# A change to a kernel

A Trainium2 kernel in raw Bass for eight cores. Each change is traced through the code before it is run; then its result is given, and at the end why.

## The inputs

From the reference program:

~~~python
kernel_name = 'mk_prb_d2_jaxref_1024_593dd6'
~~~

The reference program's inputs, by name, type and shape, before any split over the cores:

~~~text
L0_attn_x: float32 [8, 2048, 1024]
L0_attn_conv_w: float32 [1024, 1, 4]
L0_attn_conv_b: float32 [1024]
L0_attn_in_proj_w: float32 [320, 1024]
L0_attn_in_proj_b: float32 [320]
L0_attn_A_log: float32 [64]
L0_attn_out_proj_w: float32 [1024, 64]
L0_attn_out_proj_b: float32 [1024]
L0_ffn_gate_w: float32 [8, 1024]
L0_ffn_gate_bias: float32 [8]
L0_ffn_w1: float32 [8, 1024, 1024]
L0_ffn_w3: float32 [8, 1024, 1024]
L0_ffn_w2: float32 [8, 1024, 1024]
L0_ffn_sw1: float32 [2048, 1024]
L0_ffn_sw3: float32 [2048, 1024]
L0_ffn_sw2: float32 [1024, 2048]
L1_attn_Wq: float32 [1024, 1024]
L1_attn_Wk: float32 [1024, 1024]
L1_attn_Wv: float32 [1024, 1024]
L1_attn_Wo: float32 [1024, 1024]
L1_ffn_router_w: float32 [8, 1024]
L1_ffn_w1: float32 [8, 4096, 1024]
L1_ffn_b1: float32 [8, 4096]
L1_ffn_w2: float32 [8, 1024, 4096]
L1_ffn_b2: float32 [8, 1024]
~~~

## The kernel

This version passes the check below. Parts that the changes do not touch are left out, as marked.

~~~python
import numpy as np
import itertools
from contextlib import ExitStack
import concourse.bass as bass
import concourse.mybir as mybir
from concourse.bass_utils import run_bass_kernel_spmd
F32 = mybir.dt.float32
BF16 = mybir.dt.bfloat16
I32 = mybir.dt.int32
U32 = mybir.dt.uint32
AF = mybir.ActivationFunctionType
ALU = mybir.AluOpType
AX = mybir.AxisListType
D = 1024
T = 2048
# ... lines 16 to 21 left out
CW = 512
NCH = T // CW
NTT = T // 128
# ... lines 25 to 27 left out
NBLK = T // 64
NQ = NTT * NBLK
VG = 256
TS = 256
NTILE = 23
NFT = F1 // 128
NCK = 16
CKE = 128 * 4096
# ... lines 36 to 42 stand in the diff
PD = 3 * DS
class Sig:
    def __init__(self, h):
        self.h = h
# ... lines 47 to 57 left out
        for _ in g:
            raise AssertionError("a part has more steps than were counted")
def build():
    nc = bass.Bass("TRN2", target_bir_lowering=False)
    def ext(name, shape):
        return nc.dram_tensor(name, shape, F32, kind="ExternalInput").ap()
# ... lines 64 to 81 left out
    d_wo = ext("wo", [D, D])
    d_lw = [ext(f"l1w{i}", [NE * CKE]) for i in range(NCK)]
# ... lines 84 to 92 stand in the diff
            return ctx.enter_context(nc.sbuf_tensor(name, shape, dt))
        def ps(name, shape, dt, ctx):
            return ctx.enter_context(nc.psum_tensor(name, shape, dt))
        def sig(name):
            return Sig(top.enter_context(nc.semaphore(name)))
        xn = sb("xn", [128, KT * T], BF16)
# ... lines 99 to 101 left out
        rowi = sb("rowi", [128, 128], BF16)
        coli = sb("coli", [128, 128], BF16)
# ... lines 104 to 107 left out
        thr = sb("thr", [128, NE], F32)
# ... lines 109 to 114 stand in the diff
        negE = sb("negE", [128, NBLK * 64], BF16)
        eps_ln = sb("eps_ln", [128, 1], F32)
        qscale = sb("qscale", [128, 1], F32)
        def xnv(k, c):
            return xn[:, k * T + c * CW: k * T + (c + 1) * CW]
# ... lines 120 to 127 stand in the diff
                self.tef = sb(f"{name}_tef", [128, NTILE], F32)
                self.logits, self.exp_in, self.exp_out, self.chosen_ok, self.ranks, self.placed, self.gates = (
                    sig(f"{name}_{n}") for n in ("lg", "xi", "xo", "ch", "rk", "pl", "gk"))
# ... lines 131 to 199 left out
            def place(self, v, rk, only_new):
# ... lines 201 to 212 left out
                v.tensor_reduce(ap(self.nt8, 0, (1, NE), (1, 1)), ap(self.cmp8, 0, (NE, NE), (1, NE)),
                                axis=AX.X, op=ALU.add)
# ... lines 215 to 222 left out
                v.tensor_reduce(ap(self.tef, 0, (1, NTILE), (1, 1)), ap(self.cmpt, 0, (NE, NTILE), (1, NE)),
                                axis=AX.X, op=ALU.add)
# ... lines 225 to 233 left out
                if only_new:
                    v.memset(self.new[:, 0:1], 1.0)
                    v.tensor_tensor(self.new[:, 1:NTILE], self.tef[:, 1:NTILE], self.tef[:, 0:NTILE - 1], ALU.not_equal)
                    v.tensor_scalar(self.cmpt[:, 0:NTILE], self.tef[:], float(CKE), float(-NE * CKE), ALU.mult, ALU.add)
# ... lines 238 to 240 left out
                    v.tensor_scalar(self.te[:], self.cmpt[:, 0:NTILE], float(NE * CKE), None, ALU.add)
                else:
# ... lines 243 to 263 stand in the diff
        with nc.Block("init", no_gpsimd_drain=True) as blk, \
                nc.sbuf_tensor("blkx_tmp", [128, NBLK * 64], BF16) as blkx, \
                nc.sbuf_tensor("rmod_tmp", [128, 1], BF16) as rmod:
            @blk.sync
            def _(s):
                s.dma_start(out=gbias_tok[:], in_=d_gbias).then_inc(s_ldb.h, 16)
                s.dma_start(out=b1_sb[:], in_=d_b1).then_inc(s_b1.h, 16)
            @blk.gpsimd
            def _(g):
                g.iota(rowi[:, :], [[0, 128]], channel_multiplier=1,
                       allow_small_or_imprecise_dtypes=True)
                g.iota(coli[:, :], [[1, 128]], channel_multiplier=0,
                       allow_small_or_imprecise_dtypes=True)
                g.iota(blkx[:, :], [[1, NBLK], [0, 64]], channel_multiplier=0,
                       allow_small_or_imprecise_dtypes=True)
                g.drain().then_inc(s_iota.h, 1)
                for dst, src in [(gatew_b, d_gatew), (routerw_b, d_routerw)]:
                    g.dma_start(out=dst[:].rearrange("p (k m) -> p k m", k=KT),
                                in_=src.rearrange("(k p) m -> p k m", p=128)).then_inc(s_ldg.h, 16)
                g.dma_start(out=b2_sb[:], in_=d_b2).then_inc(s_ldg.h, 16)
            @blk.vector
            def _(v):
                v.memset(ones[:], 1.0)
                v.memset(eps_ln[:], EPS_LN)
                v.memset(qscale[:], 0.125)
                v.wait_ge(s_iota.h, 1)
                v.tensor_tensor(ustr[:], rowi[:], coli[:], ALU.is_lt)
                v.tensor_scalar(thr[:], coli[:, 0:NE], float(TS), 0.5, ALU.mult, ALU.add)
# ... lines 292 to 298 stand in the diff
                                blkx[:], ALU.is_equal)
                v.drain()
                v.tensor_scalar(negE[:], negE[:], -1.0, None, ALU.mult)
        s_ldw, s_wm, s_taps, s_cb, s_cbe, s_z, s_zero = (
            sig(n) for n in ("s_ldw", "s_wm", "s_taps", "s_cb", "s_cbe", "s_z", "s_zero"))
        x_ld = [sig(f"x_ld{i}") for i in range(3)]
        x_st = [sig(f"x_st{i}") for i in range(3)]
        ln_v, ln_s, ln_n, ln_t, ln_e = (sig(n) for n in ("ln_v", "ln_s", "ln_n", "ln_t", "ln_e"))
        ip_mm, ip_ev, ss_a, ss_v, ss_y = (sig(n) for n in ("ip_mm", "ip_ev", "ss_a", "ss_v", "ss_y"))
        sh_h, sh_s, sh_m, sd_mm, sd_ev = (sig(n) for n in ("sh_h", "sh_s", "sh_m", "sd_mm", "sd_ev"))
# ... lines 309 to 321 left out
        def stage_front():
            with ExitStack() as ctx, nc.Block("l0front", no_gpsimd_drain=True) as blk:
                r0.tables(ctx)
                hs = sb("hs", [128, 16 * D], BF16, ctx)
                sup = [sb(f"sup{i}", [128, 4096], BF16, ctx) for i in range(2)]
                taps = sb("taps", [128, DCONV * KT * PD], BF16, ctx)
                xt = [sb(f"xt{i}", [128, D], F32, ctx) for i in range(3)]
# ... lines 329 to 350 left out
                zsrc = hs[:, 12 * D:14 * D]
# ... lines 352 to 356 left out
                @blk.sync
                def _(s):
                    s.dma_start(out=inpw.rearrange("p (k m) -> p k m", k=KT),
                                in_=d_inpw.rearrange("(k p) m -> p k m", p=128)).then_inc(s_ldw.h, 16)
# ... lines 361 to 366 stand in the diff
                        s.dma_start(out=xt[tt % 3][:], in_=d_x[tt * 128:(tt + 1) * 128, :]).then_inc(x_ld[tt % 3].h, 16)
# ... lines 368 to 373 stand in the diff
                            n = NTT + i
                            if i >= 3:
                                s.wait_ge(x_st[n % 3].h, 16 * (i // 3))
                            s.dma_start(out=xt[n % 3][:], in_=d_x[i * 128:(i + 1) * 128, :]).then_inc(x_ld[n % 3].h, 16)
# ... lines 378 to 385 left out
                def _(g):
# ... lines 387 to 396 left out
                    g.wait_ge(r0.placed.h, 1)
                    for n in range(4):
                        for i in range(8):
                            r0.scatter(g, (n * 8 + i) // NTT, (n * 8 + i) % NTT)
                        chunk_in(g, 2 + n)
                    g.wait_ge(s_sc.h, 16 * 2 * NTT)
# ... lines 403 to 408 stand in the diff
                @blk.tensor
                def _(t):
# ... lines 411 to 432 left out
                    mm.then_inc(r0.logits.h, 1)
# ... lines 434 to 450 left out
                    t.wait_ge(r0.chosen_ok.h, 1)
                    t.wait_ge(s_cbe.h, 1)
                    t.matmul(P[3][:, 0:NC8], ustr[:], r0.chosen[:], start=True, stop=True)
                    t.matmul(P[3][:, NC8:2 * NC8], ones[:], r0.chosen[:], start=True, stop=True).then_inc(r0.ranks.h, 1)
                    for h in range(2):
# ... lines 456 to 470 left out
                        t.wait_ge(r0.placed.h, 1)
# ... lines 472 to 559 left out
                def _(s):
                    s.wait_ge(s_ldw.h, 16 * 5)
                    s.activation(asml[:, 0:1], alog[:], AF.Exp).then_inc(ss_a.h, 1)
                    for i in range(NTT + 1):
                        if i < NTT:
                            s.wait_ge(ln_v.h, i + 1)
                            s.activation(rs[i % 2][:], mv[i % 2][:, 1:2], AF.Sqrt, bias=eps_ln[:]).then_inc(ln_s.h, 1)
                        if i >= 1:
                            tt = i - 1
                            s.wait_ge(ln_t.h, tt + 1)
                            s.activation(xn[:].rearrange("p (k t) -> p k t", k=KT)[:, :, tt * 128:(tt + 1) * 128],
                                         P[tt % 2][:].bitcast(BF16).rearrange("p (k t) -> p k t", k=KT),
                                         AF.Copy).then_inc(ln_e.h, 1)
                    s.wait_ge(r0.exp_in.h, 1)
                    s.activation(r0.l[:], r0.l[:], AF.Exp).then_inc(r0.exp_out.h, 1)
                    for _ in weave(up_act(s, 0), 32, ssm_act(s), 4 * NCH):
                        pass
                    for _ in up_act(s, 1):
                        pass
                @blk.vector
                def _(v):
                    v.memset(zsrc, 0.0).then_inc(s_z.h, 1)
# ... lines 582 to 636 left out
                    for c in range(NCH):
                        for m, (dst, mw) in enumerate(((dc, 128), (bb, DS))):
                            n = 2 * c + m
                            v.wait_ge(ip_mm.h, n + 1)
                            v.tensor_scalar(dst[:, c * CW:(c + 1) * CW], P[4 + n % 4][0:mw, :], pb[0:mw, 2 + m:3 + m], None,
                                            ALU.add)
                            if c == NCH - 1:
                                v.drain()
                                v.tensor_copy(dst[:, T - 1:T], pb[0:mw, m:m + 1])
                            v.drain().then_inc(ip_ev.h, 1)
                    r0.place(v, P[3], True)
                    v.wait_ge(s_zero.h, 16 * NTILE)
                    for h in range(2):
                        if h == 0:
                            for _ in weave(up_dve(v, 0), 32, ssm_dve(v), 4 * NCH):
                                pass
# ... lines 653 to 655 left out
                        for i in range(NTT // 2):
                            tt = h * (NTT // 2) + i
                            x = xt[(NTT + tt) % 3]
# ... lines 659 to 661 left out
                            for dh in range(2):
                                v.tensor_add(x[:, dh * CW:(dh + 1) * CW], x[:, dh * CW:(dh + 1) * CW], P[2 * (tt % 2) + dh][:])
                            v.drain().then_inc(sd_ev.h, 1)
        e_t, e_te, e_h, e_s, e_m, e_y, e_ye = (
# ... lines 666 to 672 stand in the diff
                xgr = [sb(f"e_xgr{i}", [128, 2 * D], BF16, ctx) for i in range(2)]
# ... lines 674 to 680 stand in the diff
                @blk.gpsimd
                def _(g):
                    def weights_in(i):
                        with g.register(f"l0_tile{i}") as r:
                            g.reg_load(r, r0.te[0:1, i:i + 1])
                            at = g.snap(r, donate=True, min_val=0, max_val=(NE - 1) * CKE)
                            for ck in range(NCK0):
                                if i and ck < 4:
                                    g.wait_ge(e_h.h, (i - 1) * NFT0 + 2 * (ck + 1))
                                elif i:
# ... lines 691 to 700 stand in the diff
                    def slots_in(i):
                        if i >= 2:
                            s.wait_ge(e_t.h, 2 * (i - 1))
                        s.dma_start(out=xgr[i % 2][:].rearrange("p (r d) -> p r d", r=2),
# ... lines 705 to 721 stand in the diff
                        t.wait_ge(e_x[i % 2].h, 16 * (i // 2 + 1))
                        for z in range(2):
                            if 2 * i + z:
                                t.wait_ge(e_te.h, 2 * i + z)
                            for k4 in range(4):
                                for sh in range(2):
                                    mm = t.transpose(TB[:, k4 * TS + sh * 128: k4 * TS + (sh + 1) * 128],
# ... lines 729 to 732 left out
                    for i in range(NTILE):
# ... lines 734 to 747 left out
                        for dh in range(2):
                            t.wait_ge(e_l[4 + dh].h, 16 * (i + 1))
                            if i:
                                t.wait_ge(e_ye.h, (i - 1) * 4 + 2 * dh + 2)
# ... lines 752 to 759 left out
                def _(s):
                    for n in range(NTILE * NFT0):
                        s.wait_ge(e_h.h, n + 1)
                        if n >= 2:
                            s.wait_ge(e_m.h, n - 1)
                        s.activation(sil[n % 2][:], H[n % 3][:, 0:TS], AF.Silu).then_inc(e_s.h, 1)
                @blk.vector
                def _(v):
                    def turn(i):
                        for z in range(2):
# ... lines 770 to 775 stand in the diff
                            v.wait_ge(e_s.h, n + 1)
                            v.wait_ge(e_h.h, n + 1)
                            v.tensor_mul(hT[:, ft * TS:(ft + 1) * TS], sil[n % 2][:], H[n % 3][:, TS:2 * TS]).then_inc(e_m.h, 1)
                        if i + 1 < NTILE:
                            turn(i + 1)
# ... lines 781 to 793 stand in the diff
        aw_k = [sig(f"aw_k{i}") for i in range(2)]
        def stage_mid(wv_s, wq_s, wk_s):
# ... lines 796 to 802 stand in the diff
                TB = [ps(f"m_tb{i}", [128, D], BF16, ctx) for i in range(2)]
                LG = ps("m_lg", [128, NC8], F32, ctx)
# ... lines 805 to 832 stand in the diff
                                in_=d_wq[:, 0:128].rearrange("(k p) m -> p k m", p=128)).then_inc(aw_q[0].h, 16)
                    g.dma_start(out=wk_s[0][:].rearrange("p (k m) -> p k m", k=KT),
                                in_=d_wk[:, 0:128].rearrange("(k p) m -> p k m", p=128)).then_inc(aw_k[0].h, 16)
                @blk.tensor
                def _(t):
                    for i in range(NTT + 1):
                        if i < NTT:
                            t.wait_ge(md_n.h, i + 1)
# ... lines 841 to 852 left out
                    mm.then_inc(r1.logits.h, 1)
                    t.wait_ge(r1.chosen_ok.h, 1)
                    t.matmul(RK[:, 0:NC8], ustr[:], r1.chosen[:], start=True, stop=True)
                    t.matmul(RK[:, NC8:2 * NC8], ones[:], r1.chosen[:], start=True, stop=True).then_inc(r1.ranks.h, 1)
                    t.wait_ge(r1.gates.h, 1)
# ... lines 858 to 863 left out
                def _(s):
                    xn3 = xn[:].rearrange("p (k t) -> p k t", k=KT)
                    for i in range(NTT + 1):
                        if i < NTT:
                            s.wait_ge(md_v.h, i + 1)
                            s.activation(rs[i % 2][:], mv[i % 2][:, 1:2], AF.Sqrt, bias=eps_ln[:]).then_inc(md_s.h, 1)
                        if i >= 1:
                            tt = i - 1
                            s.wait_ge(md_t.h, tt + 1)
                            s.activation(xn3[:, :, tt * 128:(tt + 1) * 128],
                                         TB[tt % 2][:].rearrange("p (k t) -> p k t", k=KT), AF.Copy).then_inc(md_e.h, 1)
                    s.wait_ge(r1.exp_in.h, 1)
                    s.activation(r1.g[:, NTT:2 * NTT], r1.g[:, NTT:2 * NTT], AF.Exp).then_inc(r1.exp_out.h, 1)
                    for h in range(2):
                        s.wait_ge(md_gt.h, h + 1)
                        s.activation(gt[:, h * D:(h + 1) * D], TB[h][0:NE, :], AF.Copy).then_inc(md_gte.h, 1)
                @blk.vector
                def _(v):
                    for i in range(NTT + 1):
# ... lines 883 to 893 stand in the diff
                            v.bn_aggr(mv[i % 2][:], st[:].rearrange("p (c s) -> p c s", s=6))
                            v.drain().then_inc(md_v.h, 1)
                        if i >= 1:
# ... lines 897 to 902 left out
                            v.drain().then_inc(md_n.h, 1)
# ... lines 904 to 906 left out
        qk_mm, qk_ev, vp_mm, vp_ev, st_mm, st_es, st_sg, bt_v, bt_s, bt_tr, bt_cp = (
            sig(n) for n in ("qk_mm", "qk_ev", "vp_mm", "vp_ev", "st_mm", "st_es", "st_sg", "bt_v", "bt_s",
                             "bt_tr", "bt_cp"))
        at_s, at_p, at_o, at_oc = (sig(n) for n in ("at_s", "at_p", "at_o", "at_oc"))
        o_st = [sig(f"o_st{i}") for i in range(NCH)]
        o_ld = sig("o_ld")
        f_x, f_t, f_te, f_h, f_g, f_w, f_ye = (
            sig(n) for n in ("f_x", "f_t", "f_te", "f_h", "f_g", "f_w", "f_ye"))
# ... lines 915 to 921 stand in the diff
            first = {}
# ... lines 923 to 939 left out
            n_up, n_tr, n_dn = [], [0], []
# ... lines 941 to 962 left out
            with ExitStack() as ctx, nc.Block("layer1", no_gpsimd_drain=True) as blk:
                o_pair = sb("o_pair", [128, T], BF16, ctx)
                pt_e = [sb(f"pt_e{i}", [128, CW], BF16, ctx) for i in range(3)]
                pt_o = [sb(f"pt_o{i}", [128, CW], BF16, ctx) for i in range(3)]
                es = [sb(f"es{i}", [128, CW], F32, ctx) for i in range(NES)]
                mu = [sb(f"mu{i}", [128, NQ], F32, ctx) for i in range(2)]
                sg = [sb(f"sg{i}", [128, NQ], F32, ctx) for i in range(2)]
# ... lines 970 to 983 stand in the diff
                NU = NTT * NCH
# ... lines 985 to 1066 left out
                def prep_act(s, u):
                    bank = itertools.count(first[u])
                    def stats(par, j0, j1):
                        for j in range(j0, j1):
                            e_ = (u * 2 + par) * NU + j
                            s.wait_ge(st_mm.h, e_ + 1)
                            if e_ >= NES:
                                s.wait_ge(st_sg.h, e_ - NES + 1)
                            s.activation(es[e_ % NES][:], PB[next(bank) % 2][:], AF.Exp).then_inc(st_es.h, 1)
# ... lines 1076 to 1079 left out
                    def turn_sums(z):
# ... lines 1081 to 1083 left out
                        for c in range(NCH):
                            s.wait_ge(bt_tr.h, z * NCH + c + 1)
                            s.activation(btr2[uz % 2][r:r + NBLK, c * CW:(c + 1) * CW], PB[next(bank) % 2][0:NBLK, :],
                                         AF.Copy).then_inc(bt_cp.h, 1)
# ... lines 1088 to 1094 left out
                    if u % 2 == 0:
                        if u >= 4:
                            s.wait_ge(at_o.h, (u - 2) * NCH * NTT)
                        for tt in range(NTT):
                            s.wait_ge(vp_mm.h, (u // 2) * NTT + tt + 1)
                            s.activation(v_t[(u // 2) % 2][:, tt * VG:(tt + 1) * VG], PB[next(bank) % 2][:, 0:VG],
                                         AF.Copy).then_inc(vp_ev.h, 1)
# ... lines 1102 to 1105 left out
                    for c in range(NCH):
                        if u and c == NCH - 1:
                            logs(2 * u - 1)
                        for z, dst in enumerate((q2[u % 2], k2[u % 2])):
                            s.wait_ge(qk_mm.h, u * 2 * NCH + c * 2 + z + 1)
                            if z == 0:
                                s.activation(dst[:, c * CW:(c + 1) * CW], PB[next(bank) % 2][:], AF.Copy,
                                             scale=qscale[:]).then_inc(qk_ev.h, 1)
                            else:
                                s.activation(dst[:, c * CW:(c + 1) * CW], PB[next(bank) % 2][:],
                                             AF.Copy).then_inc(qk_ev.h, 1)
# ... lines 1117 to 1126 left out
                def prep_dve(v, u):
                    def stats(par, j0, j1):
                        z = u * 2 + par
                        for j in range(j0, j1):
# ... lines 1131 to 1134 left out
                            v.tensor_reduce(bass.AP(sg[par], j * 8, [[NQ, 128], [1, 8], [1, 1]]), src,
                                            axis=AX.X, op=ALU.add).then_inc(st_sg.h, 1)
# ... lines 1137 to 1214 left out
                def out_act(s, u):
                    for qc in range(NCH):
# ... lines 1217 to 1225 left out
                        if u == NPAIR - 1:
                            s.activation(xn[:, u * T + qc * CW: u * T + (qc + 1) * CW], OB[:], AF.Copy).then_inc(at_oc.h, 1)
                        else:
                            if u:
                                s.wait_ge(o_st[qc].h, 16 * u)
                            s.activation(o_pair[:, qc * CW:(qc + 1) * CW], OB[:], AF.Copy).then_inc(at_oc.h, 1)
# ... lines 1232 to 1320 left out
                def ffn_act(s):
                    yield
                    s.wait_ge(f_b.h, 1)
                    for i in range(NTILE):
                        for m in range(16):
                            n = n_up[i] + m
                            s.wait_ge(f_h.h, i * 16 + m + 1)
                            for f2 in range(2):
                                ft = 2 * m + f2
                                a = s.activation(hT[:, ft * TS:(ft + 1) * TS], FB[n % 3][:, f2 * TS:(f2 + 1) * TS], AF.Gelu,
# ... lines 1331 to 1334 left out
                        for dh in range(2):
                            for fg in range(4):
# ... lines 1337 to 1347 stand in the diff
                        for z in range(2):
                            n = n_tr[i] + z
                            v.wait_ge(f_t.h, 2 * i + z + 1)
                            v.tensor_copy(xgT[:, z * 4 * TS:(z + 1) * 4 * TS], FB[n % 3][:].bitcast(BF16)).then_inc(f_te.h, 1)
# ... lines 1352 to 1366 left out
                def ffn_pool(g):
# ... lines 1368 to 1386 left out
                    for i in range(NTILE):
                        for k in range(8):
                            chunk_in(i * NCK + k + NRING)
                        yield
# ... lines 1391 to 1403 stand in the diff
                LEAD = 40
                @blk.sync
                def _(s):
                    def slots_in(i):
                        if i:
                            s.wait_ge(f_t.h, 2 * i)
                        s.dma_start(out=xgr[:].rearrange("p (r d) -> p r d", r=2),
                                    in_=d_xg[i * TS:(i + 1) * TS, :].rearrange("(r p) d -> p r d", p=128)
                                    ).then_inc(f_x.h, 16)
                    for i in range(2):
# ... lines 1414 to 1419 stand in the diff
                            at = s.snap(r, donate=True, min_val=0, max_val=(NE - 1) * CKE)
                            for ck in PRECAST:
# ... lines 1422 to 1424 left out
                                s.dma_start(out=ring[c % NRING],
                                            in_=d_lwb[ck][bass.ds(at, CKE)].rearrange("(p f) -> p f", p=128)
                                            ).then_inc(f_l[c % NRING].h, 16)
                                if ck == PRECAST[-1] and i + 1 < NTILE:
                                    slots_in(i + 1)
                @blk.gpsimd
                def _(g):
# ... lines 1432 to 1437 stand in the diff
                def _(t):
                    for _ in weave(attention(prep_pe, out_pe, t), N_ATT, ffn_pe(t), N_FFN, LEAD):
                        pass
                @blk.scalar
                def _(s):
                    for _ in weave(attention(prep_act, out_act, s), N_ATT, ffn_act(s), N_FFN, LEAD):
                        pass
                @blk.vector
                def _(v):
                    v.memset(msk[:], 1.0)
                    v.drain()
                    v.memset(bass.AP(msk, 0, [[NQ, 128], [NBLK, NTT], [1, 1]]), 0.0)
                    v.wait_ge(s_b1.h, 16)
                    tmp = hT[:].bitcast(F32)[:, 0:NTILE * NFT]
                    for e in range(NE):
                        by_tile = bass.AP(r1.tef, 0, [[NTILE, 128], [1, NTILE], [0, NFT]])
                        row = bass.AP(b1_sb, e * NFT, [[NE * NFT, 128], [0, NTILE], [1, NFT]])
                        dst = b1t[:] if e == 0 else tmp
                        v.scalar_tensor_tensor(dst.rearrange("p (i f) -> p i f", f=NFT), by_tile, float(e), row,
                                               ALU.is_equal, ALU.mult)
                        v.drain()
                        if e:
                            v.tensor_add(b1t[:], b1t[:], tmp)
                            v.drain()
# ... lines 1462 to 1476 stand in the diff
                                s.wait_ge(c_o[tt % 3].h, 16 * (tt // 3))
                            s.dma_start(out=xr[tt % 3][:], in_=d_x1[tt * 128:(tt + 1) * 128, :]).then_inc(c_x[tt % 3].h, 16)
                        if tt >= 2:
                            z = tt - 2
                            s.wait_ge(c_a.h, z + 1)
# ... lines 1482 to 1506 stand in the diff
                                         wo_k[k][:, h * CW:(h + 1) * CW], start=(k == 0), stop=False)
                            mm = t.matmul(CB[tt % 3][h][:], gt[:, tt * 128:(tt + 1) * 128], b2_sb[:, h * CW:(h + 1) * CW],
                                          start=False, stop=True)
                        mm.then_inc(c_mm.h, 1)
                @blk.vector
                def _(v):
                    for tt in range(NTT):
                        x = xr[tt % 3]
# ... lines 1515 to 1527 stand in the diff
        q2 = [sb(f"q2_{i}", [128, T], BF16) for i in range(2)]
        k2 = [sb(f"k2_{i}", [128, T], BF16) for i in range(2)]
# ... lines 1530 to 1591 left out
~~~

## The check

Each version is built for the chip and then run in the instruction-level simulator with its race detector on. The run must end, and the outputs must be finite and agree with the reference within bounds. A version can fail by a data race, a semaphore race, a deadlock, NaN or inf, wrong values, a read of memory that it has not written, or a refusal by the build. The simulator fills memory that was never written with NaN and refuses most reads of bytes that still belong to an earlier tile.

## Change 1, to the kernel above

~~~diff
--- before.py
+++ after.py
@@ -36,7 +36,7 @@
 NRING = 4
 NC8 = NTT * NE
 PRECAST = range(4, 8)
-NES = 8
+NES = 7
 ST_LEAD, LN_AT, SUM_AT, BT_AT = 6, 10, 12, 24
 NCK0 = 6
 NFT0 = 8
@@ -84,9 +84,9 @@
     d_b1 = ext("l1b1", [128, NE * NFT])
     d_b2 = ext("l1b2", [NE, D])
     d_lwb = {ck: nc.dram_tensor(f"l1w_bf{ck}", [NE * CKE], BF16).ap() for ck in PRECAST}
-    d_x1 = nc.dram_tensor("x1_tok", [T, D], F32).ap()
+    d_x1 = nc.dram_tensor("x1_tok", [T + TS, D], F32).ap()
     d_xg = nc.dram_tensor("x_slots", [NTILE * TS, D], BF16).ap()
-    d_ys = nc.dram_tensor("y_slots", [NTILE * TS, D], F32).ap()
+    d_of = [nc.dram_tensor(f"slot_of{i}", [NTILE * TS, 2], I32).ap() for i in range(2)]
     d_o = nc.dram_tensor("o_pairs", [NH // 2, 128, T], BF16).ap()
     with ExitStack() as top:
         def sb(name, shape, dt, ctx=top):
@@ -109,6 +109,8 @@
         gatew_b = sb("gatew_b", [128, KT * NE], BF16)
         routerw_b = sb("routerw_b", [128, KT * NE], BF16)
         gbias_tok = sb("gbias_tok_s", [128, NE], F32)
+        tokf = sb("tokf", [128, NTT], F32)
+        noof = sb("noof", [128, NTILE * 2 * 2], I32)
         b1_sb = sb("b1_sb", [128, NE * NFT], F32)
         b2_sb = sb("b2_sb", [NE, D], BF16)
         gt = sb("gt", [8, T], BF16)
@@ -120,8 +122,13 @@
         def ap(t, off, *dims):
             return bass.AP(t, off, [[t.shape[1], 128]] + [list(d) for d in dims])
         class Routing:
-            def __init__(self, name):
+            def __init__(self, name, d_slot):
                 self.name = name
+                self.d_slot = d_slot
+                self.of = sb(f"{name}_of", [128, 2 * NTT * 2], I32)
+                self.slot = sb(f"{name}_slot", [128, NTILE * 2 * 2], I32)
+                self.of_ok, self.of_sc, self.slot_ld = (sig(f"{name}_{n}") for n in ("ofok", "ofsc", "sld"))
+                self.added = [sig(f"{name}_add{i}") for i in range(2)]
                 self.g = sb(f"{name}_g", [128, 2 * NTT], F32)
                 self.pos = sb(f"{name}_pos", [128, 2 * NTT], I32)
                 self.te = sb(f"{name}_te", [128, NTILE], I32)
@@ -243,21 +250,47 @@
                     v.tensor_scalar(self.te[:], self.tef[:], float(CKE), None, ALU.mult)
                 v.tensor_copy(self.pos[:], self.posf[:])
                 v.drain().then_inc(self.placed.h, 1)
+                v.tensor_copy(ap(self.of, 0, (2 * NTT, 2), (2, NTT)), ap(tokf, 0, (0, 2), (1, NTT)))
+                v.tensor_copy(self.of[:].bitcast(F32).rearrange("p (n c) -> p n c", c=2)[:, :, 1],
+                              self.g[:])
+                v.drain().then_inc(self.of_ok.h, 1)
             def spread(self, v):
                 for z in range(2):
                     v.tensor_tensor(self.by_token(self.oh[z]), self.by_token(self.oh[z]),
                                     ap(self.g, z * NTT, (1, NTT), (0, NE)), ALU.mult)
                 v.drain()
                 v.tensor_add(self.gk[:], self.oh[0][:], self.oh[1][:]).then_inc(self.gates.h, 1)
+            def scatter_of(self, g):
+                g.wait_ge(self.of_ok.h, 1)
+                for col in range(2 * NTT):
+                    g.indirect_dma_start(out=self.d_slot[:, :],
+                                         out_offset=bass.IndirectOffsetOnAxis(ap=self.pos[:, col:col + 1], axis=0),
+                                         in_=self.of[:, 2 * col:2 * col + 2], in_offset=None).then_inc(self.of_sc.h, 16)
+            def slots_of(self, s):
+                s.wait_ge(self.of_sc.h, 16 * 2 * NTT)
+                s.dma_start(out=self.slot[:].rearrange("p (n c) -> p n c", c=2),
+                            in_=self.d_slot.rearrange("(n p) c -> p n c", p=128)).then_inc(self.slot_ld.h, 16)
+            def slot_gate(self, i, sh):
+                return self.slot[:].bitcast(F32)[:, (2 * i + sh) * 2 + 1:(2 * i + sh) * 2 + 2]
+            def add_rows(self, g, i, sh, rows):
+                if i:
+                    g.wait_ge(self.added[0].h, 16 * i)
+                    g.wait_ge(self.added[1].h, 16 * i)
+                c = (2 * i + sh) * 2
+                g.indirect_dma_start(out=d_x1[:, :],
+                                     out_offset=bass.IndirectOffsetOnAxis(ap=self.slot[:, c:c + 1], axis=0),
+                                     in_=rows, in_offset=None, compute_op=ALU.add).then_inc(self.added[sh].h, 16)
             def scatter(self, g, z, tt):
                 col = z * NTT + tt
                 g.indirect_dma_start(out=d_xg[:, :],
                                      out_offset=bass.IndirectOffsetOnAxis(ap=self.pos[:, col:col + 1], axis=0),
                                      in_=xn_tok[:, tt * D:(tt + 1) * D], in_offset=None).then_inc(s_sc.h, 16)
         s_sc = sig("s_sc")
-        r0 = Routing("r0")
-        r1 = Routing("r1")
+        r0 = Routing("r0", d_of[0])
+        r1 = Routing("r1", d_of[1])
         s_iota = sig("s_iota")
+        s_noof = sig("s_noof")
+        s_ofz = sig("s_ofz")
         s_ldg = sig("s_ldg")
         s_ldb = sig("s_ldb")
         s_b1 = sig("s_b1")
@@ -292,7 +325,14 @@
                 v.tensor_tensor(ident[:], rowi[:], coli[:], ALU.is_equal)
                 v.tensor_tensor(identf[:], rowi[:], coli[:], ALU.is_equal)
                 v.tensor_scalar(rmod[:], rowi[:, 0:1], 64.0, None, ALU.is_ge)
+                v.memset(noof[:], 0)
+                v.scalar_tensor_tensor(tokf[:], coli[:, 0:NTT], 128.0, bass.AP(rowi, 0, [[128, 128], [0, NTT]]),
+                                       ALU.mult, ALU.add)
                 v.drain()
+                for half in range(2):
+                    v.tensor_scalar(bass.AP(noof, 2 * half, [[4 * NTILE, 128], [4, NTILE]]),
+                                    bass.AP(rowi, 0, [[128, 128], [0, NTILE]]), float(T + 128 * half), None, ALU.add)
+                v.drain().then_inc(s_noof.h, 1)
                 v.scalar_tensor_tensor(rmod[:], rmod[:], -64.0, rowi[:, 0:1], ALU.mult, ALU.add)
                 v.drain()
                 v.tensor_tensor(negE[:], bass.AP(rmod, 0, [[1, 128], [0, NBLK * 64]]),
@@ -361,6 +401,7 @@
                     for dst, src in [(convw, d_convw), (convb, d_convb), (inpb, d_inpb), (alog, d_alog)]:
                         s.dma_start(out=dst[:], in_=src).then_inc(s_ldw.h, 16)
                     s.wait_ge(s_z.h, 1)
+                    s.wait_ge(s_noof.h, 1)
                     for tt in range(NTT):
                         if tt >= 3:
                             s.wait_ge(ln_n.h, tt - 2)
@@ -368,6 +409,11 @@
                         for i in range(tt * NTILE // NTT, (tt + 1) * NTILE // NTT):
                             s.dma_start(out=d_xg[i * TS:(i + 1) * TS, :].rearrange("(p r) d -> p (r d)", p=128),
                                         in_=zsrc).then_inc(s_zero.h, 16)
+                    for d in d_of:
+                        s.dma_start(out=d.rearrange("(n p) c -> p n c", p=128),
+                                    in_=noof[:].rearrange("p (n c) -> p n c", c=2)).then_inc(s_ofz.h, 16)
+                    for h in range(TS // 128):
+                        s.dma_start(out=d_x1[T + h * 128:T + (h + 1) * 128, :], in_=zsrc.bitcast(F32)).then_inc(s_ofz.h, 16)
                     s.wait_ge(ln_n.h, NTT)
                     for i in range(NTT + 2):
                         if i < NTT:
@@ -403,6 +449,9 @@
                     g.dma_start(out=sdn[:], in_=d_sdn).then_inc(s_sdn.h, 16)
                     for n in range(6, 16):
                         chunk_in(g, n)
+                        if n == 8:
+                            g.wait_ge(s_ofz.h, 16 * (2 + TS // 128))
+                            r0.scatter_of(g)
                         if n >= 9 and done < FRONT_CAST:
                             cast1(g, done)
                             done += 1
@@ -666,7 +715,6 @@
             sig(n) for n in ("e_t", "e_te", "e_h", "e_s", "e_m", "e_y", "e_ye"))
         e_x = [sig(f"e_x{i}") for i in range(2)]
         e_l = [sig(f"e_l{i}") for i in range(NCK0)]
-        e_st = [sig(f"e_st{i}") for i in range(4)]
         def stage_experts0():
             with ExitStack() as ctx, nc.Block("l0exp", no_gpsimd_drain=True) as blk:
                 w = [sb(f"e_w{i}", [128, 4096], BF16, ctx) for i in range(NCK0)]
@@ -674,7 +722,7 @@
                 xgT = sb("e_xgT", [128, KT * TS], BF16, ctx)
                 hT = sb("e_hT", [128, NFT0 * TS], BF16, ctx)
                 sil = [sb(f"e_sil{i}", [128, TS], F32, ctx) for i in range(2)]
-                y_sb = [sb(f"e_ysb{i}", [128, CW], F32, ctx) for i in range(4)]
+                y_sb = [sb(f"e_ysb{i}", [128, D], F32, ctx) for i in range(2)]
                 H = [ps(f"e_h{i}", [128, 2 * TS], F32, ctx) for i in range(3)]
                 TB = ps("e_tb", [128, 4 * TS], BF16, ctx)
                 Y = [ps(f"e_yp{i}", [128, CW], F32, ctx) for i in range(4)]
@@ -691,10 +739,18 @@
                                     g.wait_ge(e_y.h, (i - 1) * 2 + ck - 3)
                                 g.dma_start(out=w[ck][:], in_=d_l0w[ck][bass.ds(at, CKE)].rearrange("(p f) -> p f", p=128),
                                             bounds_check="skip_entire_dma").then_inc(e_l[ck].h, 16)
+                    def rows_out(i):
+                        for sh in range(2):
+                            g.wait_ge(e_ye.h, i * 4 + 3 + sh)
+                            if i == 0:
+                                g.wait_ge(r0.slot_ld.h, 16)
+                            r0.add_rows(g, i, sh, y_sb[sh][:])
                     weights_in(0)
                     for i in range(1, NTILE):
                         weights_in(i)
+                        rows_out(i - 1)
                         cast1(g, FRONT_CAST + i - 1)
+                    rows_out(NTILE - 1)
                     cast1(g, N_CAST1 - 1)
                 @blk.sync
                 def _(s):
@@ -705,17 +761,9 @@
                                     in_=d_xg[i * TS:(i + 1) * TS, :].rearrange("(r p) d -> p r d", p=128)
                                     ).then_inc(e_x[i % 2].h, 16)
                     slots_in(0)
-                    slots_in(1)
-                    for i in range(NTILE):
-                        if i + 2 < NTILE:
-                            slots_in(i + 2)
-                        for q in range(4):
-                            s.wait_ge(e_ye.h, i * 4 + q + 1)
-                            r_ = i * TS + (q % 2) * 128
-                            s.dma_start(out=d_ys[r_:r_ + 128, (q // 2) * CW:(q // 2 + 1) * CW], in_=y_sb[q][:]
-                                        ).then_inc(e_st[q].h, 16)
-                    for q in range(4):
-                        s.wait_ge(e_st[q].h, 16 * NTILE)
+                    r0.slots_of(s)
+                    for i in range(1, NTILE):
+                        slots_in(i)
                 @blk.tensor
                 def _(t):
                     def turn(i):
@@ -770,6 +818,7 @@
                             v.wait_ge(e_t.h, 2 * i + z + 1)
                             v.tensor_copy(xgT[:, z * 4 * TS:(z + 1) * 4 * TS], TB[:]).then_inc(e_te.h, 1)
                     turn(0)
+                    v.wait_ge(r0.slot_ld.h, 16)
                     for i in range(NTILE):
                         for ft in range(NFT0):
                             n = i * NFT0 + ft
@@ -781,13 +830,13 @@
                         for dh in range(2):
                             v.wait_ge(e_y.h, 2 * i + dh + 1)
                             for sh in range(2):
-                                q = 2 * dh + sh
                                 if i:
-                                    v.wait_ge(e_st[q].h, 16 * i)
-                                v.tensor_copy(y_sb[q][:], Y[q][:]).then_inc(e_ye.h, 1)
+                                    v.wait_ge(r0.added[sh].h, 16 * i)
+                                v.tensor_scalar(y_sb[sh][:, dh * CW:(dh + 1) * CW], Y[2 * dh + sh][:], r0.slot_gate(i, sh),
+                                                None, ALU.mult).then_inc(e_ye.h, 1)
         md_v, md_s, md_n, md_t, md_e, md_gt, md_gte = (
             sig(n) for n in ("md_v", "md_s", "md_n", "md_t", "md_e", "md_gt", "md_gte"))
-        m_x, m_g, m_st = ([sig(f"{n}{i}") for i in range(3)] for n in ("m_x", "m_g", "m_st"))
+        m_x = [sig(f"m_x{i}") for i in range(3)]
         wo_ld = sig("wo_ld")
         aw_v = sig("aw_v")
         aw_q = [sig(f"aw_q{i}") for i in range(2)]
@@ -796,7 +845,6 @@
             with ExitStack() as ctx, nc.Block("mid", no_gpsimd_drain=True) as blk:
                 r1.tables(ctx)
                 xt = [sb(f"m_xt{i}", [128, D], F32, ctx) for i in range(3)]
-                yr = [[sb(f"m_yr{z}_{i}", [128, D], F32, ctx) for i in range(3)] for z in range(2)]
                 st = sb("m_stt", [128, 12], F32, ctx)
                 mv = [sb(f"m_mv{i}", [128, 2], F32, ctx) for i in range(2)]
                 rs = [sb(f"m_rs{i}", [128, 1], F32, ctx) for i in range(2)]
@@ -805,28 +853,14 @@
                 RK = ps("m_rk", [128, 2 * NC8], F32, ctx)
                 @blk.sync
                 def _(s):
-                    for i in range(NTT + 2):
-                        if i < NTT:
-                            if i >= 3:
-                                s.wait_ge(m_st[i % 3].h, 16 * (i // 3))
-                                s.wait_ge(md_n.h, i - 2)
-                            s.dma_start(out=xt[i % 3][:], in_=d_x1[i * 128:(i + 1) * 128, :]).then_inc(m_x[i % 3].h, 16)
-                        if i >= 2:
-                            tt = i - 2
-                            s.wait_ge(md_v.h, tt + 1)
-                            s.dma_start(out=d_x1[tt * 128:(tt + 1) * 128, :], in_=xt[tt % 3][:]).then_inc(m_st[tt % 3].h, 16)
-                    for i in range(3):
-                        s.wait_ge(m_st[i].h, 16 * ((NTT - i + 2) // 3))
+                    for i in range(2):
+                        s.wait_ge(r0.added[i].h, 16 * NTILE)
+                    for i in range(NTT):
+                        if i >= 3:
+                            s.wait_ge(md_n.h, i - 2)
+                        s.dma_start(out=xt[i % 3][:], in_=d_x1[i * 128:(i + 1) * 128, :]).then_inc(m_x[i % 3].h, 16)
                 @blk.gpsimd
                 def _(g):
-                    for tt in range(NTT):
-                        if tt >= 3:
-                            g.wait_ge(md_v.h, tt - 2)
-                        for z in range(2):
-                            col = z * NTT + tt
-                            g.indirect_dma_start(out=yr[z][tt % 3][:], out_offset=None, in_=d_ys[:, :],
-                                                 in_offset=bass.IndirectOffsetOnAxis(ap=r0.pos[:, col:col + 1], axis=0)
-                                                 ).then_inc(m_g[tt % 3].h, 16)
                     g.dma_start(out=wv_s[:].rearrange("p (k m) -> p k m", k=KT),
                                 in_=d_wv[:, 0:VG].rearrange("(k p) m -> p k m", p=128)).then_inc(aw_v.h, 16)
                     g.dma_start(out=wq_s[0][:].rearrange("p (k m) -> p k m", k=KT),
@@ -883,11 +917,6 @@
                         if i < NTT:
                             x = xt[i % 3]
                             v.wait_ge(m_x[i % 3].h, 16 * (i // 3 + 1))
-                            v.wait_ge(m_g[i % 3].h, 32 * (i // 3 + 1))
-                            for z in range(2):
-                                v.scalar_tensor_tensor(x[:], yr[z][i % 3][:], r0.g[:, z * NTT + i:z * NTT + i + 1], x[:],
-                                                       ALU.mult, ALU.add)
-                                v.drain()
                             v.bn_stats(st[:, 0:6], x[:, 0:CW])
                             v.bn_stats(st[:, 6:12], x[:, CW:D])
                             v.drain()
@@ -915,7 +944,6 @@
         f_b = sig("f_b")
         f_l = [sig(f"f_l{i}") for i in range(NRING)]
         f_lc = [sig(f"f_lc{i}") for i in range(NRING)]
-        f_st = [sig(f"f_st{i}") for i in range(2)]
         NPAIR = NH // 2
         def stage_l1(ring, wv_s, wq_s, wk_s, q2, k2, v_t, wo_k):
             kinds = []
@@ -970,14 +998,14 @@
                 lml = sb("lml", [128, 2 * NQ], F32, ctx)
                 dl = sb("dl", [128, NQ], F32, ctx)
                 bw = sb("bw", [128, NQ], F32, ctx)
-                msk = sb("msk", [128, NQ], F32, ctx)
+                msk = sb("msk", [128, NQ], BF16, ctx)
                 zt = sb("zt", [128, NTT], F32, ctx)
                 btr2 = [sb(f"btr2_{i}", [128, T], BF16, ctx) for i in range(2)]
                 hT = sb("hT", [128, NFT * TS], BF16, ctx)
                 xgr = sb("xgr", [128, 2 * D], BF16, ctx)
                 xgT = sb("xgT", [128, KT * TS], BF16, ctx)
                 b1t = sb("b1t", [128, NTILE * NFT], F32, ctx)
-                y_sb = [sb(f"y_sb{i}", [128, CW], F32, ctx) for i in range(2)]
+                y_sb = [sb(f"y_sb{i}", [128, D], F32, ctx) for i in range(2)]
                 SE, SO, OB = (ps(n, [128, CW], F32, ctx) for n in ("at_se", "at_so", "at_ob"))
                 PB = [ps(f"at_pb{i}", [128, CW], F32, ctx) for i in range(2)]
                 FB = [ps(f"fb{i}", [128, CW], F32, ctx) for i in range(3)]
@@ -1337,11 +1365,12 @@
                                 if fg == 3:
                                     s.wait_ge(f_w.h, i * 8 + dh * 4 + 4)
                                     for sh in range(2):
-                                        y = i * 4 + dh * 2 + sh
-                                        if y >= 2:
-                                            s.wait_ge(f_st[y % 2].h, 16 * (y // 2))
-                                        s.activation(y_sb[y % 2][:], FB[(n_dn[i] + 2 * dh + sh) % 3][:],
-                                                     AF.Copy).then_inc(f_ye.h, 1)
+                                        if i == 0:
+                                            s.wait_ge(r1.slot_ld.h, 16)
+                                        elif dh == 0:
+                                            s.wait_ge(r1.added[sh].h, 16 * i)
+                                        s.activation(y_sb[sh][:, dh * CW:(dh + 1) * CW], FB[(n_dn[i] + 2 * dh + sh) % 3][:],
+                                                     AF.Copy, scale=r1.slot_gate(i, sh)).then_inc(f_ye.h, 1)
                                 yield
                 def ffn_dve(v):
                     def turn(i):
@@ -1391,13 +1420,12 @@
                         yield
                         for dh in range(2):
                             for fg in range(4):
-                                if fg == 3:
+                                if dh == 1 and fg == 3:
                                     for sh in range(2):
-                                        y = i * 4 + dh * 2 + sh
-                                        g.wait_ge(f_ye.h, y + 1)
-                                        r_ = i * TS + sh * 128
-                                        g.dma_start(out=d_ys[r_:r_ + 128, dh * CW:(dh + 1) * CW], in_=y_sb[y % 2][:]
-                                                    ).then_inc(f_st[y % 2].h, 16)
+                                        g.wait_ge(f_ye.h, i * 4 + 3 + sh)
+                                        if i == 0:
+                                            g.wait_ge(r1.slot_ld.h, 16)
+                                        r1.add_rows(g, i, sh, y_sb[sh][:])
                                 chunk_in(i * NCK + 8 + dh * 4 + fg + NRING)
                                 yield
                 N_FFN = 1 + NTILE * 10
@@ -1414,6 +1442,7 @@
                         s.wait_ge(s_cast1[i].h, 16 * N_CAST1 // 2)
                     s.wait_ge(s_sc.h, 16 * 4 * NTT)
                     slots_in(0)
+                    r1.slots_of(s)
                     for i in range(NTILE):
                         with s.register(f"l1_tile{i}") as r:
                             s.reg_load(r, r1.te[0:1, i:i + 1])
@@ -1432,6 +1461,7 @@
                     for z in range(2):
                         for tt in range(NTT):
                             r1.scatter(g, z, tt)
+                    r1.scatter_of(g)
                     for _ in weave(attention(prep_pool, out_pool, g), N_ATT, ffn_pool(g), N_FFN, LEAD):
                         pass
                 @blk.tensor
@@ -1462,15 +1492,16 @@
                     v.drain().then_inc(f_b.h, 1)
                     for _ in weave(attention(prep_dve, out_dve, v), N_ATT, ffn_dve(v), N_FFN, LEAD):
                         pass
-        c_x, c_g, c_o = ([sig(f"{n}{i}") for i in range(3)] for n in ("c_x", "c_g", "c_o"))
-        c_mm, c_ev, c_a = (sig(n) for n in ("c_mm", "c_ev", "c_a"))
+        c_x, c_o = ([sig(f"{n}{i}") for i in range(3)] for n in ("c_x", "c_o"))
+        c_mm, c_a = (sig(n) for n in ("c_mm", "c_a"))
         def stage_sum(wo_k):
             with ExitStack() as ctx, nc.Block("sum", no_gpsimd_drain=True) as blk:
                 xr = [sb(f"xr{i}", [128, D], F32, ctx) for i in range(3)]
-                yr = [[sb(f"yr{z}_{i}", [128, D], F32, ctx) for i in range(3)] for z in range(2)]
                 CB = [[ps(f"cb{i}_{h}", [128, CW], F32, ctx) for h in range(2)] for i in range(3)]
                 @blk.sync
                 def _(s):
+                    for i in range(2):
+                        s.wait_ge(r1.added[i].h, 16 * NTILE)
                     for tt in range(NTT + 2):
                         if tt < NTT:
                             if tt >= 3:
@@ -1482,25 +1513,13 @@
                             s.dma_start(out=d_y[z * 128:(z + 1) * 128, :], in_=xr[z % 3][:]).then_inc(c_o[z % 3].h, 16)
                     for i in range(3):
                         s.wait_ge(c_o[i].h, 16 * ((NTT - i + 2) // 3))
-                @blk.gpsimd
-                def _(g):
-                    for i in range(2):
-                        g.wait_ge(f_st[i].h, 16 * 2 * NTILE)
-                    for tt in range(NTT):
-                        if tt >= 3:
-                            g.wait_ge(c_a.h, tt - 2)
-                        for z in range(2):
-                            col = z * NTT + tt
-                            g.indirect_dma_start(out=yr[z][tt % 3][:], out_offset=None, in_=d_ys[:, :],
-                                                 in_offset=bass.IndirectOffsetOnAxis(ap=r1.pos[:, col:col + 1], axis=0)
-                                                 ).then_inc(c_g[tt % 3].h, 16)
                 @blk.tensor
                 def _(t):
                     t.wait_ge(wo_ld.h, 16 * KT)
                     t.wait_ge(o_ld.h, 16)
                     for tt in range(NTT):
                         if tt >= 3:
-                            t.wait_ge(c_ev.h, tt - 2)
+                            t.wait_ge(c_a.h, tt - 2)
                         for h in range(2):
                             for k in range(KT):
                                 t.matmul(CB[tt % 3][h][:], xn[:, k * T + tt * 128: k * T + (tt + 1) * 128],
@@ -1515,13 +1534,7 @@
                         v.wait_ge(c_x[tt % 3].h, 16 * (tt // 3 + 1))
                         v.wait_ge(c_mm.h, tt + 1)
                         v.tensor_add(x[:, 0:CW], x[:, 0:CW], CB[tt % 3][0][:])
-                        v.tensor_add(x[:, CW:D], x[:, CW:D], CB[tt % 3][1][:]).then_inc(c_ev.h, 1)
-                        v.wait_ge(c_g[tt % 3].h, 32 * (tt // 3 + 1))
-                        v.drain()
-                        v.scalar_tensor_tensor(x[:], yr[0][tt % 3][:], r1.g[:, tt:tt + 1], x[:], ALU.mult, ALU.add)
-                        v.drain()
-                        v.scalar_tensor_tensor(x[:], yr[1][tt % 3][:], r1.g[:, NTT + tt:NTT + tt + 1], x[:],
-                                               ALU.mult, ALU.add).then_inc(c_a.h, 1)
+                        v.tensor_add(x[:, CW:D], x[:, CW:D], CB[tt % 3][1][:]).then_inc(c_a.h, 1)
         stage_front()
         stage_experts0()
         v_t = [sb(f"v_t{i}", [128, NTT * VG], BF16) for i in range(2)]
~~~

### Trace

1. The diff, in order.
   - `NES` goes 8 to 7, so there is one less `es` buffer.
   - `d_x1` grows to T+TS = 2304 rows. `d_ys` goes, and two `[5888, 2]` I32 tables `d_of` come.
   - New SBUF: `tokf`, `noof`, and per Routing `of` and `slot`. New semaphores: `of_ok`, `of_sc`, `slot_ld`, `added[0..1]`, `s_noof`, `s_ofz`.
   - `place` fills `of`. New methods are `scatter_of`, `slots_of`, `slot_gate` and `add_rows`.
   - Init fills `noof` and `tokf`.
   - Front: sync writes `d_of` from `noof` and rows T.. of `d_x1` from `zsrc`. The pool queue scatters after chunk 8.
   - Experts0: `y_sb` becomes two `[128, D]`, scaled by the gate and added into `d_x1`. `e_st` goes.
   - Mid: no gather and no write-back. `m_g`, `m_st` and `yr` go.
   - Layer 1: `msk` is BF16, `y_sb` is `[128, D]`, `f_st` becomes `added`.
   - Sum: no gather; `c_ev` and `c_g` go.

2. `NES = 7`. Activation e_ waits `st_sg >= e_ - 6` before it rewrites `es[e_ % 7]`. The last user of that slot is e_-7, whose count is e_-6, so the reuse is guarded. The lead constant `ST_LEAD` is 6. The DVE side is only partly printed, so its exact lead rests on left-out lines.

3. Table contents. `slot[p, n]` holds row n*128+p with n = 2i+half. `noof` offset 2*half with step 4 over 23 tiles puts T+128*half+p in column 0 of n = 2i+half. The largest index is 2048+128+127 = 2303, inside 2304 rows. Column 1 stays 0, which is gate 0.0. `rowi` at most 127 and `coli` are exact in bf16, and `tokf` reaches 15*128+127 = 2047, exact in fp32. The `memset` of `noof` and its partial overwrite are separated by `v.drain()`. No fault.

4. `of`. The first copy writes even columns with dims (32, 2), (2, 16), so element 2*(z*16+tt) gets token tt*128+p. The second writes odd columns from `self.g`. They are disjoint, and the drain increments `of_ok`. The gates are computed in left-out lines. `scatter_of` waits `of_ok`, issues 32 scatters, and `slots_of` waits the full 16*32 = 512. Their rows are distinct slots.

5. Is the initial fill of `d_of` ordered before the r0 scatter? `s_ofz` gets 2 DMAs from the loop over `d_of` and 2 from `range(TS // 128)`. The pool waits `16 * (2 + 2)` = 64, the full count. The r1 scatter follows on the same engine. Closed. `noof` itself is guarded by sync's `s_noof` wait.

6. The fill of `d_x1[T:]` reads `zsrc.bitcast(F32)`: 2048 bf16 columns become 1024 fp32, the right shape. `zsrc = hs[:, 12 * D:14 * D]` is zeroed before `s_z`. Who rewrites those bytes, and does it wait for these reads?
   - Sync issues, for tt = 0..15, the x load and its share of 23 zero DMAs with `s_zero`. Only after that loop come the two `zsrc` reads with `s_ofz`.
   - The vector engine runs `v.wait_ge(s_zero.h, 16 * NTILE)` = 368 and then the h = 0 weave with `up_dve`, whose product is `hs`. The value 368 counts the 23 old zero DMAs only; the two new ones raise a different semaphore.
   - `s_ofz` is a new name, so every wait on it is in the diff: one, on the pool queue at n == 8.

7. Can the pool wait order the vector write indirectly? The pool reaches n == 8 after `chunk_in(g, 8)`. Chunks run 0..15 over two halves. With eight chunks per half, all of half 0 (0..7) is loaded before the wait, so half 0 can fill all of `hs` (16 pieces of 1024, columns 12D:14D included) while the pool has not reached it. The bodies of `chunk_in` and `up_dve` are left out, but being untouched they cannot name `s_ofz`. The even split follows from two halves sharing 16 chunks and `hs` being reused per half.

8. Can queue order help? The last load that the vector waits for before the up stage is x tile 15, issued before the two new reads. The next sync loads are used in the down stage, after the half 0 writes. The Trainium skill's DMA page also says that completion on an issuing engine is not FIFO and only the full count shows that a DMA is done. So `d_x1[T + h*128 ...] <- zsrc` and the DVE write of `hs[:, 12D:14D]` have no ordering edge. In time the reads would probably be over long before; an ordering-based detector still reports it.

9. Experts0. `e_ye` for tile i goes 4i+1 (dh0, sh0), +2 (dh0, sh1), +3 (dh1, sh0), +4 (dh1, sh1). `rows_out` waits 4i+3+sh, which covers both halves of `y_sb[sh]`. The DVE waits `added[sh] >= 16*i` before rewriting. `weights_in(i)` needs only `e_h` and `e_y` of tile i-1, which do not need add i-1, so no cycle. At the last tile i = 22, add waits 352, and mid waits 368.

10. Accumulate conflicts. The DMA page warns that accumulates on the same bytes in flight lose writes. Adds sh = 0 and sh = 1 of one tile can overlap in time, but a tile belongs to one expert, so a token appears once, and dummy rows differ by 128. Between tiles both `added` waits stand. The adds leave from gpsimd, as accumulation requires, with fp32 on both sides. Closed.

11. Mid and layer 1. Mid reads `d_x1` after both `added` waits, and `m_x` reaches the vector before layer 1 adds. `xt` reuse waits `md_n >= i-2`. In layer 1, ACT waits `added[sh] >= 16*i` at dh = 0, the pool adds at dh = 1, fg = 3 of tile i-1, and the scatter is issued before the weave: no cycle. The scale is a `[128, 1]` fp32 pointer, legal on ACT.

12. Sum. PSUM reuse waits `c_a >= tt-2`, raised by the last add that reads `CB`; VectorE is strict FIFO. The output DMA waits `c_a`. Layer-1 space cannot be totalled from the printed lines.

13. The adds, tables and counts hold. The weak access is the new read of `zsrc`, counted on `s_ofz`, while the vector that reuses `hs` waits `s_zero` only. The forecast is a race report in the front stage; what remains uncertain is a detector that looks only at actual overlap, and the left-out bodies.

Verdict before the run: it fails with a data race (chance of passing: 32 in 100).

### Result

The version failed with a data race.

~~~text
RaceCondition: Single-core race (core 0)
WRITE(hs) without proper synchronization with prior op READ(hs) that updates s_ofz to 64, but this WRITE only waited on s_ofz >= 0. The prior op is SDMA packets on HWDGE queue of SP (qSPDynamicHW) engines 0,1,2,3,4,5,6,7,8,9,10,11,12,13,14,15 (#49 on engine 0).
Prior Instruction I-159 :  SP DMACopy out=[dt.float32@x1_tok_set+2228224:[[1024, 128], [1, 1024]]] in=[dt.float32@hs_set+6144:[[8192, 128], [1, 1024]]] queue=qSPDynamicHW mode=Copy oob_is_err=True cce_op=AluOpType.bypass single_packet=False ant_dge_precooked=True  update:S[s_ofz]+=16
Current Instruction I-3569 : DVE TensorTensor out=[dt.bfloat16@hs_set+12288:[[16384, 128], [1, 512]]] in=[dt.float32@sil0_set:[[512, 128], [1, 512]], dt.float32@fp5_set:[[512, 128], [1, 512]]] op=AluOpType.mult  update:S[sh_m]++1
~~~

## Why change 1 failed

Another version passed the same check. Against the failing version:

~~~diff
--- before.py
+++ after.py
@@ -695,6 +695,7 @@
                             v.drain().then_inc(ip_ev.h, 1)
                     r0.place(v, P[3], True)
                     v.wait_ge(s_zero.h, 16 * NTILE)
+                    v.wait_ge(s_ofz.h, 16 * (2 + TS // 128))
                     for h in range(2):
                         if h == 0:
                             for _ in weave(up_dve(v, 0), 32, ssm_dve(v), 4 * NCH):
~~~

The change adds two DMAs that read `zsrc`, which is `hs[:, 12 * D:14 * D]`: `in_=zsrc.bitcast(F32)).then_inc(s_ofz.h, 16)`. The vector engine later writes shared-expert products into the same columns. Before that it runs only `v.wait_ge(s_zero.h, 16 * NTILE)`, which is 368 and counts the 23 older zero DMAs.

In the message, I-159 reads `hs_set+6144` in fp32, which is bf16 column 12288 = 12D. Its target offset 2228224 is row 2176, so it is the h = 1 copy, the one that brings `s_ofz` to 64. I-3569 writes 512 columns from 12288 and "only waited on s_ofz >= 0". The one wait on `s_ofz` was on the pool queue.

In the first kernel every read of `zsrc` raised `s_zero`, so that wait protected the columns.

The added `v.wait_ge(s_ofz.h, 16 * (2 + TS // 128))` waits for the full 64 and cures it. The rule is in the Trainium skill's page on DMA: only the full completion count shows that a DMA is done.

The missing order exists on a chip too. A lost race would put finite product values into rows T and above of `d_x1`. The printed loads of `d_x1` stop at `NTT` tiles, so by the printed code the output would stay right (not run).

The trace in hindsight. Steps 6 to 8 decided it: two reads of `zsrc` counted on `s_ofz`, against a vector wait on `s_zero` alone. Recounted: 2 + 2 DMAs give 64, 16*23 = 368, column 12*1024 = 12288, slot row limit 2303, adds 352 and 368. Step 7 rested on a guess about left-out `chunk_in` and `up_dve`; the message settles it, since the write had no inherited wait on `s_ofz`. The doubt whether the detector needs actual overlap is settled as well: a missing wait is enough. Steps 2 and 12 left the DVE lead and the layer-1 space open; the passing version, differing by one wait, settles both for the check.

To carry over. When a change adds another DMA that reads a borrowed scratch region and counts it on a new semaphore, check that the engine which next overwrites that region waits for the new count, not only for the old one.
